# A change to a kernel

A Trainium2 kernel in raw Bass. Each change is traced through the code before it is run; then its result is given, and at the end why.

## The inputs

The reference program's inputs, by name, type and shape:

~~~text
x: float32 [3125, 256]
src: int32 [100000]
dst: int32 [100000]
L0_gnn_w_in: float32 [256, 256]
L0_gnn_b_in: float32 [256]
L0_gnn_ln1_g: float32 [2, 256]
L0_gnn_ln1_b: float32 [2, 256]
L0_gnn_ln2_g: float32 [2, 256]
L0_gnn_ln2_b: float32 [2, 256]
L0_gnn_wq: float32 [2, 256, 256]
L0_gnn_bq: float32 [2, 256]
L0_gnn_wk: float32 [2, 256, 256]
L0_gnn_bk: float32 [2, 256]
L0_gnn_wv: float32 [2, 256, 256]
L0_gnn_bv: float32 [2, 256]
L0_gnn_wo: float32 [2, 256, 256]
L0_gnn_bo: float32 [2, 256]
L0_gnn_w1: float32 [2, 256, 1024]
L0_gnn_b1: float32 [2, 1024]
L0_gnn_w2: float32 [2, 1024, 256]
L0_gnn_b2: float32 [2, 256]
L0_ffn_Wr: float32 [256, 8]
L0_ffn_br: float32 [8]
L0_ffn_W1: float32 [8, 256, 512]
L0_ffn_b1: float32 [8, 512]
L0_ffn_W2: float32 [8, 512, 256]
L0_ffn_b2: float32 [8, 256]
L0_ffn_gamma: float32 [256]
L0_ffn_beta: float32 [256]
~~~

## The kernel

This version passes the check below. Parts that the changes do not touch are left out, as marked.

~~~python
from contextlib import ExitStack
import concourse.bass as bass
from concourse import mybir
ALU = mybir.AluOpType
ACT = mybir.ActivationFunctionType
AX = mybir.AxisListType
F32 = mybir.dt.float32
BF16 = mybir.dt.bfloat16
I32 = mybir.dt.int32
U32 = mybir.dt.uint32
N, D, E = 3125, 256, 100000
H, DH = 8, 32
LAYERS, FFN = 2, 1024
NEXP, FE, TOPK = 8, 512, 2
# ... lines 15 to 17 left out
TN = 125
NT = N // TN
BT = 5
NBATCH = NT // BT
BLK = 512
NBLK = -(-E // BLK)
CH = BLK // P
VG = 4
NG = -(-(NBLK + NT - 1) // VG)
NG += -(NG - 2) % 3
NV = NG * VG
GC = VG * CH
NC = NV * CH
HV = NV // 2
LB = NBLK // 2
BIG = 1e30
ROW = 2 * D
WOFF = D - 2 * H
WCOL = D + 2 * H
QC = D + H
# ... lines 38 to 42 left out
def hold(eng, sem, value, passed):
    eng.wait_ge(sem, value)
    eng.sem_inc(passed, 1)
class Steps:
    def __init__(self, sem, base=0):
        self.sem, self.base, self.n = sem, base, 0
    def did(self, ins):
        ins.then_inc(self.sem, 1)
        self.n += 1
        return self.n
    def sync(self, eng, n=None):
        eng.wait_ge(self.sem, self.base + (self.n if n is None else n))
PASSES = {
    "in": ["norm", "turn", "proj", "norm", "turn", "qkv"],
    "mid": ["agg", "turn", "proj", "norm", "turn", "mlp", "norm", "turn", "qkv"],
    "last": ["agg", "turn", "proj", "norm", "turn", "mlp", "norm"],
    "moe": ["take", "turn", "mlp", "norm"],
}
def count(kind, *names):
    return sum(s in names for s in PASSES[kind])
PREP_IND = 16
# ... lines 64 to 70 stand in the diff
        def sb(name, shape, dt=F32):
            return ctx.enter_context(nc.sbuf_tensor(name, shape, dt))
        def sem(name):
            return ctx.enter_context(nc.semaphore(name))
        def scratch(name, shape, dt=F32):
            return nc.dram_tensor(name, shape, dt, kind="Internal").ap()
        src_rows = scratch("src_rows", [NBLK + 1, BLK], I32)
        dst_rows = scratch("dst_rows", [NBLK + 1, BLK], I32)
        key_line = scratch("key_line", [1, NC * P + 2])
        dl_line = scratch("dl_line", [1, NC * P], BF16)
        pen_f = scratch("pen_f", [1, NC * P + P], BF16)
        pen_b = scratch("pen_b", [1, NC * P], BF16)
        kv_table = scratch("kv_table", [N, ROW])
        kv_table2 = scratch("kv_table2", [N, ROW])
        h_dram = scratch("h_dram", [N, D])
        ring = sb("ring", [P, RING])
        acc = sb("acc", [TN, NT * WCOL])
        qs = sb("qs", [TN, NT * 3 * QC], BF16)
# ... lines 89 to 126 left out
        small = sb("small", [P, 64])
        stat = sb("stat", [TN, BT, 6])
        mv = sb("mv", [TN, BT, 2])
        rs = sb("rs", [TN, BT])
        exp_ix = sb("exp_ix", [1, 2], I32)
        o = 0
        def part(n, p=P):
            nonlocal o
            v = ring[0:p, o:o + n]
            o += n
            return v
        up_T = part(FFN // P * BT * TN).rearrange("p (f n) -> p f n", f=FFN // P)
        kv_b = part(BT * ROW, TN).rearrange("p (j c) -> p j c", j=BT)
        tok = part(BT * D, TN).rearrange("p (j c) -> p j c", j=BT)
        tok_T = part(2 * BT * TN).rearrange("p (a n) -> p a n", a=2)
        qf = part(BT * QC, TN).rearrange("p (j c) -> p j c", j=BT)
# ... lines 143 to 148 stand in the diff
        w_down = part(FFN // P * D).rearrange("p (f n) -> p f n", f=FFN // P)
        row_qkv, row_sq, row_down = part(3 * D, 1), part(D, 1), part(D, 1)
        assert o <= RING
        o = 0
        e_i = part(2 * 2 * BLK, HV).rearrange("p (a m e) -> p a m e", a=2, m=2)
        e_src = part(2 * BLK, HV).rearrange("p (m e) -> p m e", m=2)
        e_dst = part(2 * BLK, HV).rearrange("p (m e) -> p m e", m=2)
        e_val = part(2 * BLK, HV).rearrange("p (m e) -> p m e", m=2)
        e_key = part(2 * BLK, HV).rearrange("p (m e) -> p m e", m=2)
        e_dl = part(2 * BLK, HV).rearrange("p (m e) -> p m e", m=2)
        e_prev = part(2 * BLK, HV).rearrange("p (m e) -> p m e", m=2)
        e_next = part(2 * BLK, HV).rearrange("p (m e) -> p m e", m=2)
# ... lines 161 to 171 left out
        bank = [ctx.enter_context(nc.psum_tensor(f"bank{i}", [P, 512], F32)) for i in range(8)]
        b_q, b_ss, b_acc, b_ch, b_p, b_hot = bank[0:2], bank[2], bank[3:5], bank[5], bank[6], bank[7]
        hot_T = b_hot[:, 0:CH * P // 2].bitcast(BF16).rearrange("p (c e) -> p c e", c=CH)
        chunk = ring[:, :].rearrange("p (g c w) -> p g c w", g=SLOTS, c=GC)
        acc_t = acc[:, :].rearrange("p (t w) -> p t w", t=NT)
        iota_v = part(NV)
        ind = part(2 * NV, LB).rearrange("p (a v) -> p a v", a=2)
        assert o <= RING
        S = {n: sem(n) for n in (
            "sp_passed", "pool_passed", "dve_passed", "pool_const", "pads", "edges_in", "edges_copied", "last_in", "prep", "prep_pe", "blocks", "keys", "penalties",
            "prep_done", "edges_over", "rows_in", "lines_out", "lines_in", "turned_rows",
            "w_in_dma", "w_pe", "w_dve", "w_step", "kv_out", "h_out", "out_done", "pass_over",
            "tab0", "tab1", "tab2", "hot_turned", "hot_copied", "onehot", "q_ready", "q_used", "score", "ss_ready", "ss_copied",
            "ch_dve", "ch_pe", "ch_act", "ix_staged", "w_ready", "d_ready", "agg", "agg_used", "edge_step", "route",
# ... lines 186 to 192 stand in the diff
        PASS_NO = {"in": 0, "mid": 1, "last": 2, "moe": 3}
        b2_rows = x_in[0:1, 0:TOPK, :]
        MLP_CUT = ((0, 3 * TN), (3 * TN, 2 * TN))
        def tiles_of(engine, visit, n):
            _, t = nc.values_load_multi_w_load_instructions(
                t_row[0:1, bass.ds(visit, n)], engines=[engine], min_val=0, max_val=NT - 1,
                skip_runtime_bounds_check_because="t_row is a count cut off at NT - 1")
            return t
        def in_slots(eng, group):
            for k in range(SLOTS):
                group(k, k, True)
            with eng.Fori(1, STEADY) as i:
# ... lines 205 to 218 left out
        vec, ten, sca, gps, syn = nc.vector, nc.tensor, nc.scalar, nc.gpsimd, nc.sync
        @block.sync
        def _(sp):
            sp.dma_start(o_load.bitcast(I32), A["src"].rearrange("(p c) -> p c", p=TN)).then_inc(S["edges_in"], 16)
            sp.dma_start(o_load2.bitcast(I32), A["dst"].rearrange("(p c) -> p c", p=TN)).then_inc(S["edges_in"], 16)
# ... lines 224 to 227 left out
            sp.dma_start(li[LB - 1:LB, 1:2], A["dst"].rearrange("(a e) -> a e", a=1)[:, E - 1:E]).then_inc(S["last_in"], 16)
# ... lines 229 to 239 left out
            sp.dma_start(key_line[:, 0:1], small[0:1, 10:11]).then_inc(S["lines_out"], 16)
            sp.dma_start(key_line[:, NC * P + 1:NC * P + 2], small[0:1, 10:11]).then_inc(S["lines_out"], 16)
# ... lines 242 to 257 left out
            def load_w(kind, layer):
# ... lines 259 to 262 left out
                else:
                    todo += [(w_sq[:, :, :], A["L0_gnn_wo"][layer].rearrange("(a p) n -> p a n", p=P)),
# ... lines 265 to 267 left out
                             (w_down[:, :, :], A["L0_gnn_w2"][layer].rearrange("(f p) n -> p f n", p=P)),
                             (row_down[:, :], A["L0_gnn_b2"][layer:layer + 1, :]),
                             (g_col[:, 2, :], A["L0_gnn_ln2_g"][layer].rearrange("(a p) -> p a", p=P)),
                             (g_col[:, 3, :], A["L0_gnn_ln2_b"][layer].rearrange("(a p) -> p a", p=P))]
                if kind in ("in", "mid"):
                    nl = 0 if kind == "in" else layer + 1
                    for i, n in enumerate("qkv"):
                        todo += [(w_qkv[:, :, i * D:(i + 1) * D], A[f"L0_gnn_w{n}"][nl].rearrange("(a p) n -> p a n", p=P)),
                                 (row_qkv[:, i * D:(i + 1) * D], A[f"L0_gnn_b{n}"][nl:nl + 1, :])]
                    todo += [(g_col[:, 0, :], A["L0_gnn_ln1_g"][nl].rearrange("(a p) -> p a", p=P)),
                             (g_col[:, 1, :], A["L0_gnn_ln1_b"][nl].rearrange("(a p) -> p a", p=P))]
                for o_, i_ in todo:
# ... lines 280 to 294 stand in the diff
                            sp.dma_start(kv_out.rearrange("(t p) c -> p t c", p=TN)[:, bass.ds(it * BT + j, 1), :],
# ... lines 296 to 308 stand in the diff
                        hold(sp, S["agg"], k * VG + (layer * NV - (SLOTS - 1) * VG), S["sp_passed"])
                    t = S[f"tab{slot}"]
                    for hh in range(H):
                        for d, line in ((0, pen_f), (1, pen_b)):
                            sp.dma_start(pens[hh * GC:(hh + 1) * GC, slot, d, :],
                                         line[:, bass.ds(k * (GC * P), GC * P)].rearrange("a (c e) -> (a c) e", e=P)).then_inc(t, 16)
                    sp.dma_start(dt[:, slot, :], dl_line[:, bass.ds(k * (GC * P), GC * P)].to_broadcast([TN, GC * P])).then_inc(t, 16)
                in_slots(sp, group)
            sp.wait_ge(S["prep_done"], 1)
            load_w("in", 0)
            kv_in = kv_out = kv_table
# ... lines 320 to 324 left out
            kv_out = kv_table2
            dense("mid")
            kv_in = kv_table2
# ... lines 328 to 334 left out
            sp.dma_start(w_qkv[:, 0, 0:2 * NEXP].rearrange("p (a n) -> p a n", a=2), A["L0_ffn_Wr"].rearrange("(a p) n -> p a n", p=P)).then_inc(r, 16)
            sp.dma_start(row_qkv[:, 0:NEXP], A["L0_ffn_br"].rearrange("(a n) -> a n", a=1)).then_inc(r, 16)
            sp.dma_start(row_qkv[:, D:2 * D], A["L0_ffn_gamma"].rearrange("(a n) -> a n", a=1)).then_inc(r, 16)
            sp.dma_start(row_qkv[:, 2 * D:3 * D], A["L0_ffn_beta"].rearrange("(a n) -> a n", a=1)).then_inc(r, 16)
            sp.wait_ge(S["chosen"], 1)
            f = FE // P
            for i in range(TOPK):
                ex = sp.value_load(exp_ix[0:1, i:i + 1], min_val=0, max_val=NEXP - 1)
                sp.dma_start(w_up[:, :, i * FE:(i + 1) * FE], A["L0_ffn_W1"].rearrange("x (a p) n -> p (x a) n", p=P)[:, bass.ds(ex * 2, 2), :]).then_inc(r, 16)
                sp.dma_start(up_bias[:, i * f:(i + 1) * f], A["L0_ffn_b1"].rearrange("x (f p) -> p (x f)", p=P)[:, bass.ds(ex * f, f)]).then_inc(r, 16)
                sp.dma_start(w_down[:, i * f:(i + 1) * f, :], A["L0_ffn_W2"].rearrange("x (f p) n -> p (x f) n", p=P)[:, bass.ds(ex * f, f), :]).then_inc(r, 16)
                sp.dma_start(b2_rows[:, i, :], A["L0_ffn_b2"][bass.ds(ex, 1), :]).then_inc(r, 16)
            dense("moe")
        @block.gpsimd
        def _(pool):
            c = S["pool_const"]
            gps.iota(iota_f[:, :], pattern=[[1, P]], base=0, channel_multiplier=0, allow_small_or_imprecise_dtypes=True).then_inc(c, 1)
            gps.iota(iota_p[:, :], pattern=[[0, 1]], base=0, channel_multiplier=1, allow_small_or_imprecise_dtypes=True).then_inc(c, 1)
            gps.iota(iota_v, pattern=[[1, NV]], base=0, channel_multiplier=0, allow_small_or_imprecise_dtypes=True).then_inc(c, 1)
# ... lines 354 to 359 left out
            for a, rows in enumerate((src_rows, dst_rows)):
                for m in range(2):
                    gps.indirect_dma_start(out=e_i[:, a, m, :].bitcast(I32), out_offset=None, in_=rows,
                                           in_offset=bass.IndirectOffsetOnAxis(ap=small[0:HV, 12 + m:13 + m].bitcast(U32), axis=0)).then_inc(S["rows_in"], 16)
            def dense(kind):
                s, n_norm = PS[kind], count(kind, "norm")
                with pool.Fori(0, NBATCH) as it:
                    for k in range(n_norm):
                        hold(pool, s["stat"], it * (n_norm * BT) + (k + 1) * BT, S["pool_passed"])
                        gps.tensor_scalar(rs[:, :], mv[:, :, 1], EPS, 1.0, ALU.add, ALU.mult).then_inc(s["rs_step"], 1)
                        hold(pool, s["rs_step"], it * n_norm + k + 1, S["pool_passed"])
                        gps.tensor_tensor(rs[:, :], rs[:, :], half[0:TN, :], ALU.pow).then_inc(s["rs_ready"], 1)
            def gathers(layer):
                def group(k, slot, first):
                    if not first:
                        hold(pool, S["agg"], k * VG + (layer * NV - (SLOTS - 1) * VG - VG + 1), S["pool_passed"])
                    gps.tensor_copy(stage_ix[:, slot, :], src_ix[:, bass.ds(k * GC, GC)]).then_inc(S["ix_staged"], 1)
                    hold(pool, S["ix_staged"], k + (layer * NG + 1), S["pool_passed"])
                    for cc in range(GC):
                        if cc and cc % CH == 0 and not first:
                            hold(pool, S["agg"], k * VG + (layer * NV - SLOTS * VG + cc // CH + 1), S["pool_passed"])
                        gps.indirect_dma_start(out=chunk[:, slot, cc, :], out_offset=None, in_=table,
                                               in_offset=bass.IndirectOffsetOnAxis(ap=stage_ix[:, slot, cc:cc + 1], axis=0)).then_inc(gath[slot][cc // CH], 16)
                in_slots(pool, group)
            dense("in")
            pool.wait_ge(S["kv_out"], NT * 16)
            pool.wait_ge(S["pass_over"], 1)
            pool.wait_ge(S["h_out"], NBATCH * 16)
# ... lines 388 to 390 left out
            pool.wait_ge(S["kv_out"], 2 * NT * 16)
            pool.wait_ge(S["pass_over"], 2)
            pool.wait_ge(S["h_out"], 2 * NBATCH * 16)
# ... lines 394 to 398 left out
        def _(pe):
# ... lines 400 to 402 left out
            for m in range(2):
                for j in range(2):
                    mm = ten.matmul(bank[1][0:HV, m:m + 1], ind[:, j, m * HV:(m + 1) * HV], ones[0:LB, 0:1], start=(j == 0), stop=(j == 1))
            mm.then_inc(S["prep_pe"], 1)
            pe.wait_ge(S["pool_const"], 5)
            pe.wait_ge(S["penalties"], 1)
            for a, t in enumerate((e_src, e_next)):
                for m in range(2):
                    for j in range(CH):
                        mm = ten.transpose(bank[2 + 2 * a + m][:, j * HV:(j + 1) * HV], t[:, m, j * P:(j + 1) * P], ident[0:HV, 0:HV])
            mm.then_inc(S["turned_rows"], 1)
            ten.transpose(bank[0][0:H, 256:256 + P], lane_h[:, :], ident[:, :]).then_inc(S["turned_rows"], 1)
            def fold(kind):
                pe.wait_ge(S["w_in_dma"], 16 * W_TOTAL[kind])
                mm = None
                if kind in ("in", "mid"):
                    for c0, c1, b in ((0, 512, bank[4]), (512, 768, bank[5])):
                        for a in range(2):
                            mm = ten.matmul(b[0:1, 0:c1 - c0], g_col[:, 1, a:a + 1], w_qkv[:, a, c0:c1], start=(a == 0), stop=(a == 1))
                if kind in ("mid", "last"):
                    for f in range(FFN // P):
                        for a in range(2):
                            mm = ten.matmul(bank[6][:, f:f + 1], w_up[:, a, f * P:(f + 1) * P], g_col[:, 3, a:a + 1], start=(a == 0), stop=(a == 1))
                mm.then_inc(S["w_pe"], 1)
            def dense(kind):
                s = PS[kind]
                n_turn, n_mm = count(kind, "turn") * BT, count(kind, "proj", "mlp", "qkv") * BT
                n_used = count(kind, "proj", "mlp") * BT
                n_mlp = FFN // P * 2
                with pe.Fori(0, NBATCH) as it:
                    turn = used = kvc = 0
                    for stage in PASSES[kind]:
                        if stage == "turn":
                            for j in range(BT):
                                pe.wait_ge(s["tok"], it * n_turn + turn + j + 1)
                                if j >= 2:
                                    pe.wait_ge(s["evac"], it * n_turn + turn + j - 1)
                                for a in range(2):
                                    mm = ten.transpose(bank[j % 2][:, a * TN:(a + 1) * TN], tok[:, j, a * P:(a + 1) * P], ident[0:TN, 0:TN])
                                mm.then_inc(s["turned"], 1)
                            turn += BT
# ... lines 444 to 451 stand in the diff
                                    mm = ten.matmul(o_, tok_T[:, a, j * TN:(j + 1) * TN], w_sq[:, a, :], start=False, stop=(a == 1))
                                mm.then_inc(s["mm"], 1)
                            used += BT
                        elif stage == "mlp":
                            pe.wait_ge(s["evac"], it * n_turn + turn)
                            for n in range(n_mlp):
                                f, (c0, cn) = n // 2, MLP_CUT[n % 2]
                                if n >= 4:
                                    pe.wait_ge(s["gelu"], it * n_mlp + n - 3)
                                for a in range(2):
                                    mm = ten.matmul(bank[n % 4][:, 0:cn], w_up[:, a, f * P:(f + 1) * P], tok_T[:, a, c0:c0 + cn], start=(a == 0), stop=(a == 1))
# ... lines 463 to 470 stand in the diff
                                    mm = ten.matmul(o_, up_T[:, f, j * TN:(j + 1) * TN], w_down[:, f, :], start=False, stop=(f == FFN // P - 1))
                                mm.then_inc(s["mm"], 1)
                            used += BT
                        elif stage == "qkv":
                            for j in range(BT):
                                pe.wait_ge(s["evac"], it * n_turn + turn - BT + j + 1)
                                if j >= 2:
                                    pe.wait_ge(s["kvc"], it * BT + j - 1)
                                for c0, c1, b in ((0, 512, bank[4 + 2 * (j % 2)]), (512, 768, bank[5 + 2 * (j % 2)])):
                                    ten.matmul(b[0:TN, 0:c1 - c0], ones[0:1, 0:TN], row_qkv[:, c0:c1], start=True, stop=False)
                                    for a in range(2):
                                        mm = ten.matmul(b[0:TN, 0:c1 - c0], tok_T[:, a, j * TN:(j + 1) * TN], w_qkv[:, a, c0:c1], start=False, stop=(a == 1))
                                mm.then_inc(s["mm"], 1)
            def edges(layer):
                def queries(k, slot, t, pairs, first=False):
# ... lines 486 to 490 left out
                    for b in pairs:
                        if not (first and b < 2):
                            pe.wait_ge(S["q_used"], gk * (GC // 2) + b - 1)
                        for cc in (2 * b, 2 * b + 1):
                            hot = dt[:, slot, cc * P:(cc + 1) * P]
                            for p3 in range(3):
                                mm = ten.matmul(b_q[b % 2][:, cc % 2 * D:(cc % 2 + 1) * D], hot, qs[:, bass.ds(t[b // 2] * (3 * QC) + p3 * QC, D)], start=(p3 == 0), stop=(p3 == 2))
                            for p3 in range(3):
                                mm = ten.matmul(b_ss[:, cc * H:(cc + 1) * H], hot, qs[:, bass.ds(t[b // 2] * (3 * QC) + (p3 * QC + D), H)], start=(p3 == 0), stop=(p3 == 2))
                        mm.then_inc(S["q_ready"], 1)
                def turn_hot(k, slot, v, first):
                    if not (first and v == 0):
                        pe.wait_ge(S["hot_copied"], k * VG + (layer * NV + v))
                    for c4 in range(CH):
                        cc = v * CH + c4
                        mm = ten.transpose(hot_T[:, c4, 0:TN], dt[:, slot, cc * P:(cc + 1) * P], ident_b[0:TN, 0:TN])
                    mm.then_inc(S["hot_turned"], 1)
                def maxima(k, n):
                    pe.wait_ge(S["ch_dve"], (k + layer * NG) * CH_DVE + {1: C_SP, 2: C_ENDS, 3: C_XY}[n])
                    if n == 1:
                        mm = ten.transpose(b_ch[:, 0:P], sp_e[:, :, :].rearrange("p h c -> p (h c)"), ident[:, :])
                    elif n == 2:
                        mm = ten.matmul(b_ch[0:H, 128:160], lane_h[:, :], ends[:, :, :].rearrange("p a c -> p (a c)"), start=True, stop=True)
                    else:
                        mm = ten.matmul(b_ch[:, 160:192], lane_hT[:, :], flows, start=True, stop=True)
                    mm.then_inc(S["ch_pe"], 1)
                def step(k, slot, turn, first, left):
# ... lines 518 to 525 left out
                    def sums(v):
# ... lines 527 to 530 left out
                        for c4 in range(CH):
                            cc = v * CH + c4
                            mm = ten.matmul(b_acc[v % 2][0:TN, 0:WCOL], dhot[:, cc, :], chunk[:, slot, cc, WOFF:ROW], start=(c4 == 0), stop=(c4 == CH - 1))
                        mm.then_inc(S["agg"], 1)
# ... lines 535 to 582 left out
            for a in range(2):
                for t in range(NT):
                    mm = ten.matmul(bank[0][:, a:a + 1], acc_t[:, t, a * P:(a + 1) * P], ones[0:TN, 0:1], start=(t == 0), stop=(t == NT - 1))
            mm.then_inc(S["route_pe"], 1)
            pe.wait_ge(S["route_dma"], 64)
            pe.wait_ge(S["route"], R_MEAN)
            for a in range(2):
                mm = ten.matmul(bank[1][0:1, 0:NEXP], small[:, a:a + 1], w_qkv[:, 0, a * NEXP:(a + 1) * NEXP], start=(a == 0), stop=(a == 1))
            mm.then_inc(S["route_pe"], 1)
            ten.matmul(bank[7][0:TN, :], ones[0:1, 0:TN], row_qkv[:, D:3 * D], start=True, stop=True).then_inc(S["route_pe"], 1)
            pe.wait_ge(S["route"], R_TOPW)
            ten.matmul(bank[2][:, 0:TOPK], ones[0:1, :], small[0:1, 62:64], start=True, stop=True).then_inc(S["route_pe"], 1)
# ... lines 595 to 597 left out
        def _(act):
            def dense(kind):
                s = PS[kind]
                n_turn, n_mm = count(kind, "turn") * BT, count(kind, "proj", "mlp", "qkv") * BT
                n_mlp = FFN // P * 2
                with act.Fori(0, NBATCH) as it:
                    turn = mm = 0
                    for stage in PASSES[kind]:
                        if stage == "turn":
                            for j in range(BT):
                                act.wait_ge(s["turned"], it * n_turn + turn + j + 1)
                                sca.activation(tok_T[:, :, j * TN:(j + 1) * TN], bank[j % 2][:, 0:2 * TN].rearrange("p (a n) -> p a n", a=2), ACT.Copy).then_inc(s["evac"], 1)
                            turn += BT
                        elif stage == "mlp":
                            for n in range(n_mlp):
                                f, (c0, cn) = n // 2, MLP_CUT[n % 2]
# ... lines 614 to 619 stand in the diff
                                sca.activation(qf[:, j, 0:D], b0[0:TN, 0:D], ACT.Copy)
# ... lines 621 to 630 stand in the diff
                def copy_self(k, slot):
                    act.wait_ge(S["q_ready"], (k + layer * NG) * (GC // 2) + GC // 2)
                    sca.activation(ss_e[:, slot, :, :].rearrange("p h c -> p c h"), b_ss[:, 0:P].rearrange("p (c h) -> p c h", h=H), ACT.Copy).then_inc(S["ss_copied"], 1)
                def step(k, slot, turn, first, left):
                    gk = k + layer * NG
                    def copy_hot(v):
                        act.wait_ge(S["hot_turned"], gk * VG + v + 1)
                        sca.activation(dhot[:, v * CH:(v + 1) * CH, :], hot_T[:, :, 0:TN], ACT.Copy).then_inc(S["hot_copied"], 1)
                    c = S["ch_act"]
                    act.wait_ge(S["ch_dve"], gk * CH_DVE + C_DM)
                    sca.activation(m_new[:, 2:3], m_new[:, 1:2], ACT.Exp).then_inc(c, 1)
                    copy_hot(0)
# ... lines 643 to 647 left out
                    sca.activation(b_p[:, 0:P].rearrange("p (c h) -> p c h", h=H), a0, ACT.Exp).then_inc(c, 1)
                    sca.activation(chunk[:, slot, :, WOFF:WOFF + H], a0, ACT.Exp).then_inc(c, 1)
                    sca.activation(own_e[:, :], arg[:, 1, :], ACT.Exp).then_inc(c, 1)
# ... lines 651 to 661 left out
            for n, (at, i_, w, b_) in enumerate(((R_E1, 8, NEXP, 58), (R_E2, 16, NEXP, 58), (R_E3, 60, TOPK, 58))):
                act.wait_ge(S["route"], at)
                sca.activation(small[0:1, i_:i_ + w], small[0:1, i_:i_ + w], ACT.Exp, bias=small[0:1, b_:b_ + 1]).then_inc(S["route_act"], 1)
            dense("moe")
        @block.vector
        def _(v):
# ... lines 668 to 670 left out
            vec.memset(small[0:1, 10:11], -2.0).then_inc(S["pads"], 1)
# ... lines 672 to 696 left out
            vec.tensor_copy(small[0:HV, 12:14].bitcast(U32), small[0:HV, 16:18]).then_inc(S["blocks"], 1)
# ... lines 698 to 740 left out
            v.sem_inc(S["prep_done"], 1)
            def fold(kind):
# ... lines 743 to 752 left out
                        ws.did(ts(w_qkv[:, a, D:3 * D], w_qkv[:, a, D:3 * D], g_col[:, 0, a:a + 1], None, ALU.mult))
                    ws.sync(v)
                    ws.did(ts(row_qkv[:, 0:D], row_qkv[:, 0:D], sc, None, ALU.mult))
                if kind in ("mid", "last"):
                    ws.did(tt(up_bias[:, :], up_bias[:, :], bank[6][:, 0:FFN // P], ALU.add))
                    for a in range(2):
                        ws.did(ts(w_up[:, a, :], w_up[:, a, :], g_col[:, 2, a:a + 1], None, ALU.mult))
                ws.sync(v)
                assert ws.n == W_STEPS[kind], ws.n
                v.sem_inc(S["w_dve"], 1)
            def dense(kind):
                s = PS[kind]
# ... lines 765 to 856 stand in the diff
                es.did(vec.memset(acc[:, :], 0.0))
                es.did(vec.memset(g_run[:, GC:GC + 1], -BIG))
                es.sync(v)
                def onehot(k, slot, turn):
                    v.wait_ge(S[f"tab{slot}"], turn * (17 * 16) + (layer * USES[slot] + 1) * 17 * 16)
                    ts(dt[:, slot, :], dt[:, slot, :], iota_p[0:TN, :], None, ALU.is_equal).then_inc(S["onehot"], 1)
                def scores(k, slot, turn, b):
                    gk = k + layer * NG
                    if b % 2 == 0:
                        v.wait_ge(gath[slot][b // 2], turn * (CH * 16) + (layer * USES[slot] + 1) * CH * 16)
                    v.wait_ge(S["q_ready"], gk * (GC // 2) + b + 1)
                    pair = chunk[:, slot, 2 * b:2 * b + 2, 0:D]
                    tt(pair, pair, b_q[b % 2][:, :].rearrange("p (c w) -> p c w", c=2), ALU.mult).then_inc(S["q_used"], 1)
                    if b % 2:
                        v.wait_ge(S["q_used"], gk * (GC // 2) + b + 1)
                        c0 = 2 * b - 2
                        vec.tensor_reduce(s_e[:, slot, :, c0:c0 + CH].rearrange("p h c -> p c h"),
                                          chunk[:, slot, c0:c0 + CH, 0:D].rearrange("p c (h d) -> p c h d", h=H), AX.X, ALU.add).then_inc(S["score"], 1)
# ... lines 875 to 891 left out
                def over_chunks(k, st):
                    st.sync(v)
                    pe(k, 2)
                    c0 = k * GC
# ... lines 896 to 903 left out
                def step(k, slot, turn, first, left):
# ... lines 905 to 908 left out
                    head = Steps(S["ch_dve"], (gk + 1) * CH_DVE)
# ... lines 910 to 916 left out
                    def weigh(q):
                        val = chunk[:, slot, q * CH:(q + 1) * CH, D:ROW].rearrange("p c (d h) -> p c d h", h=H)
                        w = b_p[:, q * CH * H:(q + 1) * CH * H].rearrange("p (c a h) -> p c a h", c=CH, a=1).to_broadcast([P, CH, DH, H])
                        tt(val, val, w, ALU.mult).then_inc(S["w_ready"], 1)
                    def add(q):
                        v.wait_ge(S["agg"], gk * VG + q + 1)
# ... lines 923 to 927 left out
                        tt(at, at, b_acc[q % 2][0:TN, 0:WCOL], ALU.add).then_inc(S["agg_used"], 1)
# ... lines 929 to 985 left out
                head = Steps(S["ch_dve"], layer * NG * CH_DVE)
# ... lines 987 to 990 left out
                v.sem_inc(S["edges_over"], 1)
# ... lines 992 to 1067 left out
~~~

## The check

Each version is built for the chip and then run in the instruction-level simulator with its race detector on. The run must end, and the outputs must be finite and agree with the reference within bounds. A version can fail by a data race, a semaphore race, a deadlock, NaN or inf, wrong values, a read of memory that it has not written, or a refusal by the build. The simulator fills memory that was never written with NaN and refuses most reads of bytes that still belong to an earlier tile. The race detector takes semaphore waits and drains, with what follows from them, as order. Queue order serves between TensorE's matmuls and transposes, except in the row-tile case below; on another engine it does not order a compute instruction's write after an earlier compute instruction's read, whatever the distance. It also counts as data races, when nothing orders them, two engines on one PSUM bank and 32-partition quadrant, reads included; two matmuls from different row tiles of one tiling mode into one bank and quadrant; and two Pool instructions in which different Q7 cores both read or both write the same 16 partitions, the cores being counted from each operand's start partition. A wait on an engine's compute instruction covers its earlier compute instructions. Most reads of SBUF or PSUM bytes last written under another tensor's name are refused, padding included.

## Change 1, to the kernel above

~~~diff
--- before.py
+++ after.py
@@ -64,7 +64,8 @@
 C_SP, C_ENDS, C_XY, C_DM, C_MU, C_ARG, C_SELF = 1, 5, 8, 10, 18, 21, 23
 R_MEAN, R_E1, R_E2, R_E3, R_TOPW, R_WEIGHTS = 1, 4, 17, 38, 41, 46
 W_STEPS = {"in": 7, "mid": 10, "last": 3}
-D_STEPS = {"in": 21, "mid": 26, "last": 21, "moe": 25}
+H_STEPS = {"in": 5, "mid": 5, "last": 5, "moe": 0}
+D_STEPS = {"in": 19, "mid": 24, "last": 16, "moe": 21}
 def program(nc, A, out):
     ctx = ExitStack()
     with ctx, nc.allow_non_contiguous_dma(reason="index tables and columns of vectors, once"):
@@ -143,6 +144,9 @@
         qr = part(BT * QC, TN).rearrange("p (j c) -> p j c", j=BT)
         x_in = part(BT * D, TN).rearrange("p (j c) -> p j c", j=BT)
         h_b = part(BT * D, TN).rearrange("p (j c) -> p j c", j=BT)
+        own_v = part(BT * D, TN).rearrange("p (j c) -> p j c", j=BT)
+        h_spare = kv_b.rearrange("p j c -> p (j c)")[:, 0:BT * D].rearrange("p (j c) -> p j c", j=BT)
+        h_n = {"mid": x_in, "last": h_spare, "moe": h_spare}
         w_qkv = part(2 * 3 * D).rearrange("p (a n) -> p a n", a=2)
         w_sq = part(2 * D).rearrange("p (a n) -> p a n", a=2)
         w_up = part(2 * FFN).rearrange("p (a n) -> p a n", a=2)
@@ -186,7 +190,7 @@
             "route_dma", "route_pe", "route_act", "chosen")}
         gath = [[sem(f"gath{g}{q}") for q in range(VG)] for g in range(SLOTS)]
         PS = {k: {n: sem(f"{n}_{k}") for n in (
-            "x_in", "stat", "rs_ready", "rs_step", "dve", "tok", "turned", "evac", "mm", "used", "up", "gelu", "qf", "kvc", "cast", "rest", "done")}
+            "x_in", "x_late", "out_free", "head", "stat", "rs_ready", "rs_step", "dve", "tok", "turned", "evac", "mm", "bank_free", "up", "gelu", "kvc", "done")}
             for k in PASSES}
         CH_DVE, CH_PE, CH_ACT = 23, 5, 4
         W_TOTAL = {"in": 10, "mid": 26, "last": 34}
@@ -280,15 +284,28 @@
                     sp.dma_start(o_, i_).then_inc(S["w_in_dma"], 16)
             def dense(kind):
                 s, no = PS[kind], PASS_NO[kind]
-                with sp.Fori(0, NBATCH) as it:
-                    def rows(t, c0=0, c1=None):
-                        return t.rearrange("(t p) c -> p t c", p=TN)[:, bass.ds(it * BT, BT), c0:c1]
-                    if kind in ("in", "last"):
-                        sp.dma_start(x_in[:, :, :], rows(A["x"])).then_inc(s["x_in"], 16)
-                    if kind != "in":
-                        sp.dma_start(h_b[:, :, :], rows(h_dram)).then_inc(s["x_in"], 16)
-                    if kind in ("mid", "last"):
-                        sp.dma_start(kv_b[:, :, D:ROW], rows(kv_in, D, ROW)).then_inc(s["x_in"], 16)
+                n_tok, n_used = count(kind, "turn") * BT, count(kind, "proj", "mlp") * BT
+                def rows(t, it, c0=0, c1=None):
+                    return t.rearrange("(t p) c -> p t c", p=TN)[:, bass.ds(it * BT, BT), c0:c1]
+                def load_x(it):
+                    sp.dma_start(x_in[:, :, :], rows(A["x"], it)).then_inc(s["x_late" if kind == "last" else "x_in"], 16)
+                def load_h(it):
+                    sp.dma_start(h_n[kind][:, :, :], rows(h_dram, it)).then_inc(s["x_in"], 16)
+                def load_v(it):
+                    sp.dma_start(own_v[:, :, :], rows(kv_in, it, D, ROW)).then_inc(s["x_in"], 16)
+                def batch(it, last):
+                    if not last:
+                        if kind == "in":
+                            hold(sp, s["tok"], it * n_tok + BT, S["sp_passed"])
+                            load_x(it + 1)
+                        if kind in ("mid", "last"):
+                            hold(sp, s["tok"], it * n_tok + BT, S["sp_passed"])
+                            load_v(it + 1)
+                            hold(sp, s["bank_free"], it * n_used + BT + 3, S["sp_passed"])
+                            load_h(it + 1)
+                        if kind == "last":
+                            hold(sp, s["stat"], it * (2 * BT) + 2 * BT, S["sp_passed"])
+                            load_x(it + 1)
                     if kind in ("in", "mid"):
                         for j in range(BT):
                             hold(sp, s["kvc"], it * BT + j + 1, S["sp_passed"])
@@ -296,13 +313,25 @@
                                          kv_b[:, j:j + 1, :]).then_inc(S["kv_out"], 16)
                     hold(sp, s["done"], it + 1, S["sp_passed"])
                     if kind == "moe":
-                        sp.dma_start(rows(out), h_b[:, :, :]).then_inc(S["out_done"], 16)
-                        hold(sp, S["out_done"], it * 16 + 16, S["sp_passed"])
+                        sp.dma_start(rows(out, it), h_b[:, :, :]).then_inc(S["out_done"], 16)
+                        if not last:
+                            load_h(it + 1)
+                        hold(sp, S["out_done"], it * 16 + 16, s["out_free"])
                     else:
-                        sp.dma_start(rows(h_dram), h_b[:, :, :]).then_inc(S["h_out"], 16)
-                        hold(sp, S["h_out"], it * 16 + (no * NBATCH + 1) * 16, S["sp_passed"])
-                    if kind in ("in", "mid"):
-                        hold(sp, S["kv_out"], it * (BT * 16) + (no * NBATCH + 1) * BT * 16, S["sp_passed"])
+                        sp.dma_start(rows(h_dram, it), h_b[:, :, :]).then_inc(S["h_out"], 16)
+                        if kind in ("in", "mid"):
+                            hold(sp, S["kv_out"], it * (BT * 16) + (no * NBATCH + 1) * BT * 16, S["sp_passed"])
+                        hold(sp, S["h_out"], it * 16 + (no * NBATCH + 1) * 16, s["out_free"])
+                sp.sem_inc(s["out_free"], 1)
+                if kind in ("mid", "last"):
+                    load_v(0)
+                if kind != "in":
+                    load_h(0)
+                if kind in ("in", "last"):
+                    load_x(0)
+                with sp.Fori(0, NBATCH - 1) as it:
+                    batch(it, False)
+                batch(NBATCH - 1, True)
             def tables(layer):
                 def group(k, slot, first):
                     if not first:
@@ -444,8 +473,7 @@
                         elif stage == "proj":
                             for j in range(BT):
                                 pe.wait_ge(s["evac"], it * n_turn + turn - BT + j + 1)
-                                if j >= 3:
-                                    pe.wait_ge(s["used"], it * n_used + used + j - 2)
+                                pe.wait_ge(s["bank_free"], it * n_used + used + j + 1)
                                 o_ = bank[4 + j % 3][0:TN, 0:D]
                                 ten.matmul(o_, ones[0:1, 0:TN], row_sq[:, :], start=True, stop=False)
                                 for a in range(2):
@@ -463,8 +491,7 @@
                                 mm.then_inc(s["up"], 1)
                             pe.wait_ge(s["gelu"], it * n_mlp + n_mlp)
                             for j in range(BT):
-                                if j >= 3:
-                                    pe.wait_ge(s["used"], it * n_used + used + j - 2)
+                                pe.wait_ge(s["bank_free"], it * n_used + used + j + 1)
                                 o_ = bank[4 + j % 3][0:TN, 0:D]
                                 ten.matmul(o_, ones[0:1, 0:TN], row_down[:, :], start=True, stop=False)
                                 for f in range(FFN // P):
@@ -614,6 +641,7 @@
                                 act.wait_ge(s["up"], it * n_mlp + n + 1)
                                 sca.activation(up_T[:, f, c0:c0 + cn], bank[n % 4][:, 0:cn], ACT.Gelu, bias=up_bias[:, f:f + 1]).then_inc(s["gelu"], 1)
                         elif stage == "qkv":
+                            act.wait_ge(s["out_free"], it + 1)
                             for j in range(BT):
                                 act.wait_ge(s["mm"], it * n_mm + mm + j + 1)
                                 b0, b1 = bank[4 + 2 * (j % 2)], bank[5 + 2 * (j % 2)]
@@ -621,10 +649,6 @@
                                 sca.activation(kv_b[:, j, 0:D], b0[0:TN, D:2 * D], ACT.Copy)
                                 sca.activation(kv_b[:, j, D:ROW].rearrange("p (d h) -> p h d", h=H),
                                                b1[0:TN, 0:D].rearrange("p (h d) -> p h d", h=H), ACT.Copy).then_inc(s["kvc"], 1)
-                            for r, src in ((0, qf), (1, qr)):
-                                act.wait_ge(s["qf"], it * 2 + r + 1)
-                                dst = qs[:, bass.ds(it * (BT * 3 * QC) , BT * 3 * QC)].rearrange("p (j r c) -> p j r c", j=BT, r=3)[:, :, r, :]
-                                sca.activation(dst, src, ACT.Copy).then_inc(s["cast"], 1)
                         if stage in ("proj", "mlp"):
                             mm += BT
             def edges(layer):
@@ -765,92 +789,118 @@
                 n_tok, n_mm = count(kind, "turn") * BT, count(kind, "proj", "mlp", "qkv") * BT
                 n_used = count(kind, "proj", "mlp") * BT
                 n_norm = count(kind, "norm")
-                n_x = {"in": 16, "mid": 32, "last": 48, "moe": 16}[kind]
-                with v.Fori(0, NBATCH) as it:
+                n_x = {"in": 16, "mid": 32, "last": 32, "moe": 16}[kind]
+                def tiles_of_batch(it):
+                    return acc[:, bass.ds(it * (BT * WCOL), BT * WCOL)].rearrange("p (j w) -> p j w", j=BT)
+                def norm(it, no, src, dst, ready, st):
+                    for j in range(BT):
+                        st.did(vec.bn_stats(stat[:, j, :], src[:, j, :]))
+                    hold(v, st.sem, st.base + st.n, S["dve_passed"])
+                    for j in range(BT):
+                        vec.bn_aggr(mv[:, j, :], stat[:, j, :]).then_inc(s["stat"], 1)
+                    v.wait_ge(s["stat"], it * (n_norm * BT) + (no + 1) * BT)
+                    v.wait_ge(s["rs_ready"], it * n_norm + no + 1)
+                    for j in range(BT):
+                        ins = ts(dst[:, j, 0:D], src[:, j, :], mv[:, j, 0:1], rs[:, j:j + 1], ALU.subtract, ALU.mult)
+                        if ready is None:
+                            st.did(ins)
+                        else:
+                            ins.then_inc(ready, 1)
+                def head(it):
+                    st = Steps(s["head"], it * H_STEPS[kind])
+                    if kind != "moe":
+                        v.wait_ge(s["x_in"], it * n_x + n_x)
+                    tiles = tiles_of_batch(it)
+                    if kind == "in":
+                        norm(it, 0, x_in, tok, s["tok"], st)
+                    elif kind == "moe":
+                        for j in range(BT):
+                            vec.tensor_copy(tok[:, j, :], tiles[:, j, 0:D]).then_inc(s["tok"], 1)
+                    else:
+                        z, own = tiles[:, :, 0:H], tiles[:, :, H:2 * H]
+                        val = tiles[:, :, 2 * H:WCOL].rearrange("p j (d h) -> p j d h", h=H)
+                        den = small[0:TN, 0:BT * H].rearrange("p (j h) -> p j h", h=H)
+                        mine = own_v.rearrange("p j (d h) -> p j d h", h=H)
+                        st.did(tt(den, z, own, ALU.add)); st.sync(v)
+                        st.did(ts(den, den, 1e-30, None, ALU.max)); st.sync(v)
+                        st.did(vec.reciprocal(den, den))
+                        st.did(tt(mine, mine, own.rearrange("p j (a h) -> p j a h", a=1).to_broadcast([TN, BT, DH, H]), ALU.mult)); st.sync(v)
+                        st.did(tt(mine, mine, val, ALU.add)); st.sync(v)
+                        for j in range(BT):
+                            tt(tok[:, j, :].rearrange("p (h d) -> p d h", h=H), own_v[:, j, :].rearrange("p (d h) -> p d h", h=H),
+                               den[:, j:j + 1, :].to_broadcast([TN, DH, H]), ALU.mult).then_inc(s["tok"], 1)
+                    assert st.n == H_STEPS[kind], (kind, st.n)
+                def batch(it, last):
                     st = Steps(s["dve"], it * D_STEPS[kind])
-                    mm = used = norm = tokn = 0
-                    v.wait_ge(s["x_in"], it * n_x + n_x)
-                    tiles = acc[:, bass.ds(it * (BT * WCOL), BT * WCOL)].rearrange("p (j w) -> p j w", j=BT)
-                    for k, stage in enumerate(PASSES[kind]):
-                        if stage == "agg":
-                            z, own = tiles[:, :, 0:H], tiles[:, :, H:2 * H]
-                            val = tiles[:, :, 2 * H:WCOL].rearrange("p j (d h) -> p j d h", h=H)
-                            den = small[0:TN, 0:BT * H].rearrange("p (j h) -> p j h", h=H)
-                            st.did(tt(den, z, own, ALU.add)); st.sync(v)
-                            st.did(ts(den, den, 1e-30, None, ALU.max)); st.sync(v)
-                            st.did(vec.reciprocal(den, den)); st.sync(v)
-                            mine = kv_b[:, :, D:ROW].rearrange("p j (d h) -> p j d h", h=H)
-                            def over_d(x):
-                                return x.rearrange("p j (a h) -> p j a h", a=1).to_broadcast([TN, BT, DH, H])
-                            st.did(tt(mine, mine, over_d(own), ALU.mult)); st.sync(v)
-                            st.did(tt(mine, mine, val, ALU.add)); st.sync(v)
-                            for j in range(BT):
-                                tt(tok[:, j, :].rearrange("p (h d) -> p d h", h=H), kv_b[:, j, D:ROW].rearrange("p (d h) -> p d h", h=H),
-                                   den[:, j:j + 1, :].to_broadcast([TN, DH, H]), ALU.mult).then_inc(s["tok"], 1)
-                            tokn += BT
-                        elif stage == "take":
-                            for j in range(BT):
-                                vec.tensor_copy(tok[:, j, :], tiles[:, j, 0:D]).then_inc(s["tok"], 1)
-                            tokn += BT
-                        elif stage in ("proj", "mlp"):
+                    mm = used = 0
+                    norms, turns = int(kind == "in"), 1
+                    tiles = tiles_of_batch(it)
+                    stages = PASSES[kind][1:]
+                    def next_head():
+                        if not last:
+                            v.wait_ge(s["evac"], it * n_tok + n_tok)
+                            head(it + 1)
+                    v.wait_ge(s["out_free"], it + 1)
+                    if kind == "moe":
+                        next_head()
+                    for k, stage in enumerate(stages):
+                        if stage in ("proj", "mlp"):
                             for j in range(BT):
                                 v.wait_ge(s["mm"], it * n_mm + mm + j + 1)
                                 r = bank[4 + j % 3][0:TN, 0:D]
                                 if kind == "in":
-                                    vec.tensor_copy(h_b[:, j, :], r).then_inc(s["used"], 1)
+                                    ins = vec.tensor_copy(h_b[:, j, :], r)
                                 elif kind == "moe":
-                                    tt(tok[:, j, :], tok[:, j, :], r, ALU.add).then_inc(s["used"], 1)
+                                    ins = tt(tiles[:, j, 0:D], tiles[:, j, 0:D], r, ALU.add)
+                                elif stage == "proj":
+                                    ins = tt(h_b[:, j, :], h_n[kind][:, j, :], r, ALU.add)
                                 else:
-                                    tt(h_b[:, j, :], h_b[:, j, :], r, ALU.add).then_inc(s["used"], 1)
+                                    ins = tt(h_b[:, j, :], h_b[:, j, :], r, ALU.add)
+                                ins.then_inc(s["bank_free"], 1)
                             mm += BT
                             used += BT
-                            v.wait_ge(s["used"], it * n_used + used)
+                            hold(v, s["bank_free"], it * n_used + used + 3, S["dve_passed"])
                             if kind == "last" and stage == "mlp":
+                                v.wait_ge(s["x_late"], it * 16 + 16)
                                 st.did(tt(h_b[:, :, :], h_b[:, :, :], x_in[:, :, :], ALU.add)); st.sync(v)
                         elif stage == "norm":
-                            src = x_in[:, :, :] if kind == "in" and norm == 0 else tok if kind == "moe" else h_b[:, :, :]
-                            for j in range(BT):
-                                st.did(vec.bn_stats(stat[:, j, :], src[:, j, :]))
-                            hold(v, s["dve"], st.base + st.n, S["dve_passed"])
-                            for j in range(BT):
-                                vec.bn_aggr(mv[:, j, :], stat[:, j, :]).then_inc(s["stat"], 1)
-                            norm += 1
-                            v.wait_ge(s["stat"], it * (n_norm * BT) + norm * BT)
-                            v.wait_ge(s["rs_ready"], it * n_norm + norm)
-                            feeds = k + 1 < len(PASSES[kind])
-                            for j in range(BT):
-                                dst = tok[:, j, :] if kind != "last" or feeds else tiles[:, j, 0:D]
-                                ins = ts(dst, src[:, j, :], mv[:, j, 0:1], rs[:, j:j + 1], ALU.subtract, ALU.mult)
-                                if feeds:
-                                    ins.then_inc(s["tok"], 1)
-                                else:
-                                    st.did(ins)
+                            feeds = k + 1 < len(stages)
+                            src = tiles[:, :, 0:D] if kind == "moe" else h_b
+                            dst = tok if feeds else h_b if kind == "moe" else tiles
+                            norm(it, norms, src, dst, s["tok"] if feeds else None, st)
+                            norms += 1
                             if feeds:
-                                tokn += BT
+                                turns += 1
+                                if turns == n_tok // BT:
+                                    next_head()
                             else:
-                                st.sync(v)
-                            if kind == "moe":
-                                for j in range(BT):
-                                    st.did(tt(tok[:, j, :], tok[:, j, :], bank[7][0:TN, 0:D], ALU.mult)); st.sync(v)
-                                    st.did(tt(tok[:, j, :], tok[:, j, :], bank[7][0:TN, D:2 * D], ALU.add)); st.sync(v)
-                                    st.did(tt(h_b[:, j, :], h_b[:, j, :], tok[:, j, :], ALU.add))
                                 st.sync(v)
                         elif stage == "qkv":
                             for j in range(BT):
                                 v.wait_ge(s["kvc"], it * BT + j + 1)
                                 st.did(tt(qr[:, j, 0:D], qf[:, j, 0:D], kv_b[:, j, 0:D], ALU.mult)); st.sync(v)
-                                ins = vec.tensor_reduce(qf[:, j, D:QC], qr[:, j, 0:D].rearrange("p (h d) -> p h d", h=H), AX.X, ALU.add)
-                                st.did(ins)
+                                st.did(vec.tensor_reduce(qf[:, j, D:QC], qr[:, j, 0:D].rearrange("p (h d) -> p h d", h=H), AX.X, ALU.add))
                             st.sync(v)
-                            v.sem_inc(s["qf"], 1)
                             q3 = qs[:, bass.ds(it * (BT * 3 * QC), BT * 3 * QC)].rearrange("p (j r c) -> p j r c", j=BT, r=3)
-                            v.wait_ge(s["cast"], it * 2 + 1)
-                            tt(qr, qf, q3[:, :, 0, :], ALU.subtract).then_inc(s["qf"], 1)
-                            v.wait_ge(s["cast"], it * 2 + 2)
-                            st.did(tt(q3[:, :, 2, :], qr, q3[:, :, 1, :], ALU.subtract))
+                            st.did(vec.tensor_copy(q3[:, :, 0, :], qf)); st.sync(v)
+                            st.did(tt(qr, qf, q3[:, :, 0, :], ALU.subtract)); st.sync(v)
+                            st.did(vec.tensor_copy(q3[:, :, 1, :], qr)); st.sync(v)
+                            st.did(tt(q3[:, :, 2, :], qr, q3[:, :, 1, :], ALU.subtract)); st.sync(v)
+                    if kind == "moe":
+                        v.wait_ge(s["x_in"], it * n_x + n_x)
+                        gain, shift = bank[7][0:TN, 0:D], bank[7][0:TN, D:2 * D]
+                        for x, op in ((gain, ALU.mult), (shift, ALU.add)):
+                            for j in range(BT):
+                                st.did(tt(h_b[:, j, :], h_b[:, j, :], x, op))
                             st.sync(v)
+                        st.did(tt(h_b[:, :, :], h_b[:, :, :], h_n[kind][:, :, :], ALU.add)); st.sync(v)
                     assert st.n == D_STEPS[kind], (kind, st.n)
                     v.sem_inc(s["done"], 1)
+                v.sem_inc(s["bank_free"], 3)
+                head(0)
+                with v.Fori(0, NBATCH - 1) as it:
+                    batch(it, False)
+                batch(NBATCH - 1, True)
                 v.sem_inc(S["pass_over"], 1)
             def edges(layer):
                 es = Steps(S["edge_step"], layer * 2)
~~~

### Trace

1. Hunks in order.
 - Constants: `H_STEPS` added, `D_STEPS` lowered.
 - Ring: `own_v` (BT*D = 1280 words) added; `h_spare` is a view of `kv_b`; `h_n` picks x_in or h_spare.
 - Semaphores: x_late, out_free, head, bank_free added; used, qf, cast, rest dropped.
 - SP `dense`: loads of batch it+1 are issued inside batch it; the last batch is peeled.
 - SP stores: `out_free` is raised after each store.
 - PE proj and mlp: every j waits `bank_free`, banks `4 + j % 3`.
 - ACT qkv: waits `out_free`; the casts into `qs` are removed.
 - DVE: `head(it + 1)` runs inside batch it; casts move to DVE; moe works in `tiles`.

2. Do the step counts match? Head: in 5 bn_stats; mid and last add, max, reciprocal, mult, add = 5; moe 0. Batch: in 5 + 10 + 4 = 19; mid 5 + 5 + 14 = 24; last 1 + 5 + 5 + 5 = 16; moe 10 + 5 + 5 + 1 = 21. All asserts hold.

3. Does the ring still fit? Words: up_T 5000, kv_b 2560, tok 1280, tok_T 1250, qf and qr 2640, x_in, h_b and own_v 3840, w_qkv 1536, w_sq 512, w_up and w_down 4096, rows 1280. Sum 23994. The chunk view gives RING = SLOTS*16*512 words, and 3 slots would give 24576. SLOTS is not printed; with 3 it fits by 582 words (2328 bytes).

4. SP loads against the readers of the old contents.
 - in: `load_x(it + 1)` waits tok it*10 + 5, raised by the head's last read of x_in.
 - mid and last: `own_v` waits the fifth tok of the batch, the last reader of own_v. `load_h` waits bank_free it*10 + 8, which is 3 plus the five proj additions, the only readers of `h_n`.
 - last: x_in waits stat it*10 + 10, later on DVE than the x_in addition, and a wait on an engine's compute instruction covers its earlier compute instructions.
 - moe: `load_h` follows `done`.
 The DRAM rows of it+1 and it are disjoint. These close.

5. Can SP and DVE wait on each other? In mid, batch 0, DVE reaches `next_head` after the second norm and needs x_in at 64. SP has issued both loads by then, since tok 5 and bank_free 8 are earlier on DVE. In last, x_late is loaded after stat 10 of the previous batch, and is wanted in the next batch's mlp. out_free starts at 1 and rises after each `done`, matching it + 1. No cycle appears in the printed lines.

6. Tok and tok_T reuse. `v.wait_ge(s["evac"], it * n_tok + n_tok)` comes before head(it+1) writes tok; evac follows the transposes that read it. ACT rewrites tok_T only after `turned` of it+1, and PE issues those transposes behind its qkv or mlp reads. Holds.

7. ACT's `kv_b` and `qf` writes for it+1 wait out_free it+2, raised after done(it) and after SP's waits for the kv_out and h_out stores. DVE's h_b writes have the same wait. In moe the first h_b write is the norm's output, behind that wait. Same-engine reuse of mv passes through a hold on a later bn_stats step, and reuse of stat through the wait on the bn_aggr increments. The q3 chain has a sync after each step, and both tensors are in SBUF, so the casts are legal on DVE.

8. Does `bank_free` protect the bank being rewritten? It starts with `v.sem_inc(s["bank_free"], 3)`, and PE waits `it * n_used + used + j + 1`. For global item g that is g + 1 - 3 evacuations, so items 0 to g-3 are done. Banks come from `4 + j % 3`, restarting at 4 for each stage of BT = 5: 4, 5, 6, 4, 5. Within a stage, j = 3 needs item j = 0 and gets it. At the next stage j = 0 (g = 5) takes bank 4, last used by item 3, while the wait covers only items 0, 1 and 2. Some other edge has to order item 3.

9. Which stages have that other edge? In "in", "proj" is followed by a norm whose DVE code first holds `it * n_used + used + 3`; its tok increments feed the second turn, which PE waits for. All five evacuations are covered. Mid is the same after each use, because `next_head` comes after the second norm. ACT's reads of banks 4 to 7 in qkv precede its evac of the next batch, and PE waits that evac. These close. Inside last, proj to mlp also closes through the norm.

10. Last, batch 0 to 1. DVE order: proj evacuations, norm, `next_head()` giving tok for batch 1, and only then the mlp evacuations `tt(h_b[:, j, :], h_b[:, j, :], r, ALU.add)`, items 5 to 9. PE order: up matmuls, down matmuls into banks 4, 5, 6, 4, 5, turn of batch 1, proj of batch 1. That proj's j = 0 writes bank 4 and waits:
 - evac 11, from ACT, which depends on turned and on tok 11, raised in head(1) before any mlp evacuation;
 - bank_free 10 + 0 + 0 + 1 = 11, that is 8 evacuations, items 0 to 7.
 Item 8 is mlp j = 3, DVE's read of bank 4. Nothing in PE's chain reaches it. For j = 1 the wait of 12 covers item 8, but bank 5 was read by item 9. For j = 2, 13 covers item 9 and bank 6's reader was item 7, so that one closes.

11. Could ACT's gelu or SP supply the edge? ACT waits only `up` and `turned` here; neither follows the DVE additions. `out_free` is waited by ACT only at qkv, absent from last. `x_late` and `done` are not waited by PE. The middle trip, say it = 2 to 3, repeats: wait 31 gives 28 evacuations, and the needed item is number 29 in count.

12. Moe repeats it. `next_head()` opens batch 0, so tok for batch 1 precedes the additions into `tiles`. PE's down j = 0 of batch 1 waits bank_free 6, three evacuations; bank 4 was last read by the fourth. The gelu wait depends on ACT and PE alone. The eight up chunks between only make an actual clash less likely.

13. Weight of this. The Trainium skill's PSUM page says TensorE writing while VectorE reads the same bank and quadrant is a collision, to be guarded by bank × quadrant. PE queue order does not involve DVE. In time DVE's short additions may well finish before PE's transposes and ACT's copies, so correct values are possible, but an order check by semaphores finds the pair unordered.

14. Ranking: the unordered bank 4 and 5 reuse from last's mlp into the next batch's proj is met first, then the moe one. No deadlock, count or SBUF reuse fault was found in the printed lines. The forecast is a race report on PSUM in pass "last"; the remaining doubt is whether the detector credits a wait with increments beyond its value.

Verdict before the run: it fails with a data race (chance of passing: 14 in 100).

### Result

The version failed with a data race.

~~~text
PsumBankConflict: PSUM bank conflict (core 0): PE WRITE(bank4) and the earlier DVE READ(bank4) both use PSUM bank 4, partitions 0-31, and nothing orders them: the earlier instruction is DVE instruction #5624 and engine PE is only synchronized with DVE instructions through #5623.
Prior Instruction I-12741 : DVE TensorTensor wait:S[mm_last]>=R[DVE_tmp_12738] out=[dt.float32@ring_set+14778:[[24576, 125], [1, 256]]] in=[dt.float32@ring_set+14778:[[24576, 125], [1, 256]], dt.float32@bank4_set:[[512, 125], [1, 256]]] op=AluOpType.add  update:S[bank_free_last]++1
Current Instruction I-8089 :  PE Matmult wait:S[bank_free_last]>=R[PE_tmp_8059] out=[dt.float32@bank4_set:[[512, 125], [1, 256]]] in=[dt.float32@ring_set+23482:[[24576, 1], [1, 256]], dt.float32@ones_set:[[128, 1], [1, 125]]] start_tensor_calc=True stop_tensor_calc=False tile_size=(32, 128) tile_position=(0, 0) 
~~~

## Trying a fix

Steps 10 and 12 found this fault. I-12741, DVE #5624, is the `last` mlp addition j = 3 reading bank 4; I-8089 is PE's next proj j = 0, covered only through #5623. The waits must match the restarting banks `4 + j % 3`; one more evacuation for j = 0 and 1 suffices, in proj and in mlp.

~~~diff
--- before.py
+++ after.py
@@ -474,5 +474,5 @@
                             for j in range(BT):
                                 pe.wait_ge(s["evac"], it * n_turn + turn - BT + j + 1)
-                                pe.wait_ge(s["bank_free"], it * n_used + used + j + 1)
+                                pe.wait_ge(s["bank_free"], it * n_used + used + j + 1 + int(j < 2))
                                 o_ = bank[4 + j % 3][0:TN, 0:D]
                                 ten.matmul(o_, ones[0:1, 0:TN], row_sq[:, :], start=True, stop=False)
@@ -492,5 +492,5 @@
                             pe.wait_ge(s["gelu"], it * n_mlp + n_mlp)
                             for j in range(BT):
-                                pe.wait_ge(s["bank_free"], it * n_used + used + j + 1)
+                                pe.wait_ge(s["bank_free"], it * n_used + used + j + 1 + int(j < 2))
                                 o_ = bank[4 + j % 3][0:TN, 0:D]
                                 ten.matmul(o_, ones[0:1, 0:TN], row_down[:, :], start=True, stop=False)
~~~

The waits become base plus 2, 3, 3, 4, 5. Less the three initial credits, j = 0 covers the previous stage's item 3, j = 1 its item 4, and later items their own predecessors. The first stage needs only the initial credits. DVE's additions depend on matmuls already issued, so no cycle appears. No step count or space total changes. The main doubt is a second race in the rearranged loads or heads that this report hid. Chance of passing: 80 in 100.

The patched version passed the check.

The run reports no race or other refusal; the patched version was not run on a chip. The patch cures the fault and keeps the early `next_head()`; it gives up one evacuation of lead at j = 0 and j = 1. The mlp hunk also mends moe, but neither hunk was tested alone. The forecast's "needs only the initial credits" is false: in the first stage j = 3 and j = 4 wait for 4 and 5, above the three credits.

## Why change 1 failed

The deciding rule is in the check and on the Trainium skill's PSUM page: a TensorE write and a VectorE read of one bank and quadrant must be ordered. On a chip an overlap raises `PSUM_COLLISION` and can return wrong data, though whether they overlap depends on timing.

The earlier kernel had no `used` wait for j < 3. It was protected because DVE made all evacuations before the next batch's `tok`, which PE awaits.

The trace in hindsight. Steps 8 and 10 decided it: the former shows that the credit wait misses the bank's last reader across stages, the latter that pass "last" has no other edge to cover it.

Step 12's "eight up chunks" are the eight values of f; `n_mlp = FFN // P * 2` gives 16 up groups per batch, two for each.

Step 3 left `SLOTS` open; the message's row length 24576 settles it at 3. Step 13's remark that the additions "may well finish" first is a timing guess that no run tests. Step 14's doubt, whether the detector credits a wait with increments beyond its value, is settled by the report.

Step 12's moe race is real by the code, though no run reports it. The patched version lacks it: batch 1 waits 5 + 2 = 7, four evacuations, which covers the fourth reader.

To carry over. When consumer work is moved past the signal that lets the producer start its next batch, recount the credit waits against the actual bank map. When the rotation `j % 3` restarts after five items, a wait of "three items back" does not by itself cover the last reader of the bank for j = 0 and j = 1; another edge has to order it.
